# A change to a kernel

A Trainium2 kernel in Tile. Each change is traced through the code before it is run; then its result is given, and at the end why.

## The reference

~~~python
import numpy as np
import jax
import jax.numpy as jnp
def _softmax(x, axis=-1):
    return jax.nn.softmax(x, axis=axis)
def _gelu(x):
    return jax.nn.gelu(x, approximate=True)
def _silu(x):
    return jax.nn.silu(x)
def _sigmoid(x):
    return jax.nn.sigmoid(x)
def _layernorm(x, axis=-1, eps=1e-05):
    m = jnp.mean(x, axis=axis, keepdims=True)
    v = jnp.var(x, axis=axis, keepdims=True)
    return (x - m) / jnp.sqrt(v + eps)
def _scatter_add(tgt, idx, src, axis=0):
    return tgt.at[idx].add(src)
def _segment_sum(src, seg, n):
    return jax.ops.segment_sum(src, seg, n)
kernel_name = 'mk_seq_postln_d1_jaxref_r8_41ce86'
def setup_inputs(seed: int=0):
    np.random.seed(seed)
    _w = jnp.asarray
    def _L0_attn_setup():
        import jax, jax.numpy as jnp
        import numpy as np
        HEADS = 16
        DIM_HEAD = 64
        B, T, C = (4, 256, 128)
        def apply_rope(x):
            d = x.shape[-1]
            seq_len = x.shape[1]
            inv_freq = 1.0 / 10000.0 ** (jnp.arange(0, d, 2, dtype=jnp.float32) / d)
            pos = jnp.arange(seq_len, dtype=jnp.float32)
            ang = pos[:, None] * inv_freq[None, :]
            sin = jnp.sin(ang)[None]
            cos = jnp.cos(ang)[None]
            x1, x2 = (x[..., 0::2], x[..., 1::2])
            rot = jnp.stack([x1 * cos - x2 * sin, x1 * sin + x2 * cos], axis=-1)
            return rot.reshape(x.shape)
        key = jax.random.key(seed)
        ks = jax.random.split(key, 6)
        inner = HEADS * DIM_HEAD
        w = 0.02
        return {'x': jax.random.normal(ks[0], (B, T, C), dtype=jnp.float32), 'Wq': jax.random.normal(ks[1], (C, inner), dtype=jnp.float32) * w, 'Wk': jax.random.normal(ks[2], (C, inner), dtype=jnp.float32) * w, 'Wv': jax.random.normal(ks[3], (C, inner), dtype=jnp.float32) * w, 'Wo': jax.random.normal(ks[4], (inner, C), dtype=jnp.float32) * w, 'bo': jnp.zeros((C,), dtype=jnp.float32)}
    _L0_attn_in = _L0_attn_setup()
    def _L0_ffn_setup():
        import jax, jax.numpy as jnp
        import numpy as np
        B, S, H, E, K, I = (4, 256, 128, 8, 2, 512)
        GATE_EPS = 1e-06
        LN_EPS = 1e-05
        key = jax.random.key(seed)
        k0, k1, k2, k3 = jax.random.split(key, 4)
        x = jax.random.normal(k0, (B, S, H), jnp.float32)
        gate_w = jax.random.normal(k1, (E, H), jnp.float32) * np.float32(np.sqrt(2.0 / (H + E)))
        expert_bias = jnp.zeros((E,), jnp.float32)
        w_up = jax.random.normal(k2, (E, I, H), jnp.float32) * np.float32(np.sqrt(2.0 / (H + I)))
        w_down = jax.random.normal(k3, (E, H, I), jnp.float32) * np.float32(np.sqrt(2.0 / (H + I)))
        return {'x': x, 'gate_w': gate_w, 'expert_bias': expert_bias, 'w_up': w_up, 'w_down': w_down}
    _L0_ffn_in = _L0_ffn_setup()
    _d = {'L0_attn_x': _L0_attn_in['x'], 'L0_attn_Wq': _L0_attn_in['Wq'], 'L0_attn_Wk': _L0_attn_in['Wk'], 'L0_attn_Wv': _L0_attn_in['Wv'], 'L0_attn_Wo': _L0_attn_in['Wo'], 'L0_attn_bo': _L0_attn_in['bo'], 'L0_ffn_gate_w': _L0_ffn_in['gate_w'], 'L0_ffn_expert_bias': _L0_ffn_in['expert_bias'], 'L0_ffn_w_up': _L0_ffn_in['w_up'], 'L0_ffn_w_down': _L0_ffn_in['w_down']}
    _x0 = _d['L0_attn_x']
    _d['L0_attn_x'] = jax.random.normal(jax.random.fold_in(jax.random.key(seed), 1), (8, 512, 128), dtype=_x0.dtype)
    del _x0
    return _d
def reference(L0_attn_x, L0_attn_Wq, L0_attn_Wk, L0_attn_Wv, L0_attn_Wo, L0_attn_bo, L0_ffn_gate_w, L0_ffn_expert_bias, L0_ffn_w_up, L0_ffn_w_down):
    def _L0_attn_ref(x, Wq, Wk, Wv, Wo, bo):
        import jax, jax.numpy as jnp
        import numpy as np
        HEADS = 16
        DIM_HEAD = 64
        B, T, C = (4, 256, 128)
        def apply_rope(x):
            d = x.shape[-1]
            seq_len = x.shape[1]
            inv_freq = 1.0 / 10000.0 ** (jnp.arange(0, d, 2, dtype=jnp.float32) / d)
            pos = jnp.arange(seq_len, dtype=jnp.float32)
            ang = pos[:, None] * inv_freq[None, :]
            sin = jnp.sin(ang)[None]
            cos = jnp.cos(ang)[None]
            x1, x2 = (x[..., 0::2], x[..., 1::2])
            rot = jnp.stack([x1 * cos - x2 * sin, x1 * sin + x2 * cos], axis=-1)
            return rot.reshape(x.shape)
        b, t, c = x.shape
        h, d = (HEADS, DIM_HEAD)
        scale = d ** (-0.5)
        def split_heads(z):
            return z.reshape(b, t, h, d).transpose(0, 2, 1, 3).reshape(b * h, t, d)
        q = split_heads(x @ Wq)
        k = split_heads(x @ Wk)
        v = split_heads(x @ Wv)
        q = apply_rope(q)
        k = apply_rope(k)
        sim = jnp.einsum('bid,bjd->bij', q, k) * scale
        causal = jnp.tril(jnp.ones((t, t), dtype=bool))
        sim = jnp.where(causal[None], sim, -jnp.inf)
        attn = jax.nn.softmax(sim, axis=-1)
        out = jnp.einsum('bij,bjd->bid', attn, v)
        out = out.reshape(b, h, t, d).transpose(0, 2, 1, 3).reshape(b, t, h * d)
        return out @ Wo + bo
    def _L0_ffn_ref(x, gate_w, expert_bias, w_up, w_down):
        import jax, jax.numpy as jnp
        import numpy as np
        B, S, H, E, K, I = (4, 256, 128, 8, 2, 512)
        GATE_EPS = 1e-06
        LN_EPS = 1e-05
        logits = jnp.einsum('bsh,eh->bse', x, gate_w) + expert_bias
        weights = jax.nn.softmax(logits, axis=-1)
        top_w, top_i = jax.lax.top_k(weights, K)
        top_w = top_w / (jnp.sum(top_w, axis=-1, keepdims=True) + GATE_EPS)
        sparse_w = jnp.sum(jax.nn.one_hot(top_i, E, dtype=weights.dtype) * top_w[..., None], axis=-2)
        out = jnp.zeros_like(x)
        for e in range(E):
            h = jax.nn.gelu(jnp.einsum('bsh,ih->bsi', x, w_up[e]), approximate=False)
            y = jnp.einsum('bsi,hi->bsh', h, w_down[e])
            out = out + sparse_w[..., e:e + 1] * y
        mu = jnp.mean(out, axis=-1, keepdims=True)
        var = jnp.mean(jnp.square(out - mu), axis=-1, keepdims=True)
        out = (out - mu) * jax.lax.rsqrt(var + LN_EPS)
        return out + x
    x = L0_attn_x
    x = _layernorm(x + _L0_attn_ref(x, L0_attn_Wq, L0_attn_Wk, L0_attn_Wv, L0_attn_Wo, L0_attn_bo), axis=-1)
    x = _layernorm(x + _L0_ffn_ref(x, L0_ffn_gate_w, L0_ffn_expert_bias, L0_ffn_w_up, L0_ffn_w_down), axis=-1)
    return x
_drawn_inputs = setup_inputs
def setup_inputs(seed=0):
    import zlib
    import numpy as np
    out = dict(_drawn_inputs(seed))
    spreads = {'L0_attn_bo': (0.0, 0.1), 'L0_ffn_expert_bias': (0.0, 0.1)}
    factors = {'L0_attn_Wq': 8.0, 'L0_attn_Wk': 8.0}
    for name, (base, spread) in spreads.items():
        noise = np.random.default_rng([zlib.crc32(name.encode()), seed]).standard_normal(out[name].shape)
        drawn = base * np.exp(spread * noise) if base else spread * noise
        out[name] = jnp.asarray(drawn.astype(out[name].dtype))
    for name, factor in factors.items():
        out[name] = (out[name] * factor).astype(out[name].dtype)
    return out
~~~

## The kernel

This version passes the check below. Parts that the changes do not touch are left out, as marked.

~~~python
from contextlib import ExitStack
import numpy as np
import concourse.bass as bass
import concourse.tile as tile
from concourse import mybir
from concourse._compat import with_exitstack
from concourse.bass import IndirectOffsetOnAxis
from concourse.masks import make_identity
F32 = mybir.dt.float32
F16 = mybir.dt.float16
BF16 = mybir.dt.bfloat16
I32 = mybir.dt.int32
U32 = mybir.dt.uint32
AF = mybir.ActivationFunctionType
ALU = mybir.AluOpType
AX = mybir.AxisListType
P = 128
B, T, C = 8, 512, 128
NT = T // P
HEADS, HD = 16, 64
INNER = HEADS * HD
NPAIR = HEADS // 2
E, I, K = 8, 512, 2
NI = I // P
TOK = B * T
SX = 16.0
SW = 1024.0
SQ = 8.0
SO = 64.0
MS = 16.0
EXPC = 64.0
BIG = 256.0
VW = HD + 2
QA, QB, KA, KB = range(4)
# ... lines 35 to 42 stand in the diff
    return ap.unsqueeze(axis).to_broadcast(shape)
@with_exitstack
def moe_transformer_kernel(ctx: ExitStack, tc: tile.TileContext, x, xT, wq, wk, wv, wo, bo, gwT, ebias, wuT, wdT, ropec, ropes, out, dbg=None):
    nc = tc.nc
    PS = bass.MemoryType.PSUM
    cpool = ctx.enter_context(tc.tile_pool(name="cpool", bufs=1))
    dpool = ctx.enter_context(tc.tile_pool(name="dpool", bufs=1, space=bass.MemoryType.DRAM))
    ident = cpool.tile([P, P], F32, tag="ident", name="ident")
    make_identity(nc, ident)
    cosT = cpool.tile([P, T], F32, tag="cosT", name="cosT")
    sinT = cpool.tile([P, T], F32, tag="sinT", name="sinT")
    nc.sync.dma_start(cosT, ropec)
    nc.sync.dma_start(sinT, ropes)
    cmask = cpool.tile([P, T], F32, tag="cmask", name="cmask")
    nc.gpsimd.memset(cmask, 0.0)
    nc.gpsimd.affine_select(
        cmask[:, T - P :], cmask[:, T - P :], pattern=[[-1, P]], compare_op=ALU.is_ge, fill=-1.0e30, base=0, channel_multiplier=1
    )
    triu = cpool.tile([P, P], BF16, tag="triu", name="triu")
    nc.gpsimd.memset(triu, 1.0)
    nc.gpsimd.affine_select(triu, triu, pattern=[[1, P]], compare_op=ALU.is_gt, fill=0.0, base=0, channel_multiplier=-1)
    ones16 = cpool.tile([P, P], BF16, tag="ones16", name="ones16")
    nc.gpsimd.memset(ones16, 1.0)
    iota8 = cpool.tile([P, E], F32, tag="iota8", name="iota8")
    nc.gpsimd.iota(iota8, pattern=[[1, E]], base=0, channel_multiplier=0, allow_small_or_imprecise_dtypes=True)
    toki = cpool.tile([P, B * NT], F32, tag="toki", name="toki")
    nc.gpsimd.iota(toki, pattern=[[P * K, B * NT]], base=0, channel_multiplier=K, allow_small_or_imprecise_dtypes=True)
    gw = cpool.tile([P, E], F32, tag="gw", name="gw")
# ... lines 71 to 86 stand in the diff
    nc.vector.tensor_scalar_mul(identb, ident, BIG)
    dmask = cpool.tile([P, P], F16, tag="dmask", name="dmask")
    nc.gpsimd.memset(dmask, 0.0)
    nc.gpsimd.affine_select(dmask, dmask, pattern=[[1, P]], compare_op=ALU.is_ge, fill=-60000.0, base=0, channel_multiplier=-1)
    mhalf = cpool.tile([P, 4 * NT], F32, tag="mhalf", name="mhalf")
    nc.gpsimd.memset(mhalf, -0.5)
    X1 = dpool.tile([TOK, C], F32, tag="X1", name="X1")
    bo_b = cpool.tile([P, C], F32, tag="bo_b", name="bo_b")
    nc.sync.dma_start(bo_b, bo.unsqueeze(0).to_broadcast([P, C]))
    wqkv_h = cpool.tile([P, 3, INNER], F16, tag="wqkv_h", name="wqkv_h")
    wqkv_l = cpool.tile([P, 3, INNER], F16, tag="wqkv_l", name="wqkv_l")
    wo32 = cpool.tile([P, NPAIR, C], F32, tag="wo32", name="wo32")
    nc.sync.dma_start(wo32, wo.rearrange("(p r) c -> r p c", r=P))
    SYNC = mybir.DependencyInfo(mybir.DependencyClass.Sync, mybir.DependencyReason.DATA)
    groups = {"d": [], "z": []}
    def scatter(key, dst, idx, src):
        i = nc.gpsimd.indirect_dma_start(
            out=dst[:, :], out_offset=IndirectOffsetOnAxis(ap=idx.bitcast(U32), axis=0), in_=src, in_offset=None,
        ).ins
        tc.declare_no_dep(i, group=key, reason="the rows of any two scatters differ")
        tc.add_to_no_dep_group(key, i)
        groups[key].append(i)
    def after_scatters(key, i):
        for w in groups[key]:
            tc.add_manual_dep(i.ins, w.name, SYNC, reason="reads rows that any scatter wrote")
    attn = ctx.enter_context(ExitStack())
    stage = attn.enter_context(tc.tile_pool(name="stage", bufs=2))
    p2 = attn.enter_context(tc.tile_pool(name="p2", bufs=2))
    psp = attn.enter_context(tc.tile_pool(name="psp", bufs=2, space=PS))
    def split(dst_h, dst_l, src, scale):
        nc.scalar.activation(dst_h, src, AF.Copy, scale=scale)
        nc.vector.scalar_tensor_tensor(dst_l, src, scale, dst_h, ALU.mult, ALU.subtract)
    for i, w in enumerate((wq, wk, wv)):
        for hf in range(2):
            cs = slice(hf * T, hf * T + T)
            st = stage.tile([P, T], F32, tag="st", name="st")
            nc.sync.dma_start(st, w[:, cs])
            split(wqkv_h[:, i, cs], wqkv_l[:, i, cs], st, SW)
    NS, NV = 6, 5
    ST, VH, VL = [], [], []
    for i in range(NS):
        S = cpool.tile([P, 2, 4, T], F16, tag=f"S{i}", name=f"S{i}")
        ST.append(S)
        nc.gpsimd.memset(S[HD:P, :, QB], EXPC)
        nc.gpsimd.memset(S[HD:P, :, KB], 0.0)
        nc.gpsimd.memset(S[HD : HD + 2, :, KB], EXPC)
        nc.gpsimd.memset(S[HD : HD + 1, :, KB], -MS)
    for i in range(NV):
        VH.append(cpool.tile([P, NT, 2, VW], F16, tag=f"VH{i}", name=f"VH{i}"))
        VL.append(cpool.tile([P, NT, 2, HD], F16, tag=f"VL{i}", name=f"VL{i}"))
        nc.gpsimd.memset(VH[i][:, :, :, HD:], 1.0)
    xs = {}
    def load_x(b):
        st = stage.tile([P, T], F32, tag="st", name="st")
        nc.sync.dma_start(st, xT[:, b * T : b * T + T])
        xh = p2.tile([P, T], F16, tag="xh", name=f"xh{b}")
        xl = p2.tile([P, T], F16, tag="xl", name=f"xl{b}")
        split(xh, xl, st, SX)
        xs[b] = (xh, xl)
        yield
    XR = {}
    def load_xr(b):
        xr = p2.tile([P, NT, C], F32, tag="xr", name=f"xr{b}")
        nc.sync.dma_start(xr, x[b].rearrange("(t p) c -> p t c", p=P))
        yield
        nc.gpsimd.tensor_tensor(xr, xr, bc(bo_b, 1, NT), ALU.add)
        XR[b] = xr
    TT = {}
    KLO = nc.gpsimd
    def stage_proj(p):
        b, pr = divmod(p, NPAIR)
        xh, xl = xs[b]
        cs = slice(pr * P, pr * P + P)
        if p % 2 == 0:
            TT[p // 2] = (
                p2.tile([P, 4, T], F32, tag="t1", name=f"t1{p}"),
                p2.tile([P, 4, T], F32, tag="t2", name=f"t2{p}"),
            )
        t1, t2 = TT[p // 2]
        for t in range(2):
# ... lines 167 to 171 left out
            nc.vector.tensor_tensor(t1[:, i], ps, cosT, ALU.mult)
            nc.vector.tensor_tensor(t2[:, i], ps, sinT, ALU.mult)
            yield
            yield
        if p % 2 == 1:
            for r in range(2):
                nc.gpsimd.dma_start(t1[r:P:2], t2[1 - r : P : 2], accum_op=ALU.add)
        yield
    def stage_x(p):
        t1 = TT[p // 2][0][:, 2 * (p % 2) : 2 * (p % 2) + 2]
        yield
        yield
        yield
        X = p2.tile([P, 4, T], F16, tag="X", name=f"X{p}")
        nc.scalar.copy(X[:, 1:3], t1)
        yield
        nc.vector.tensor_tensor(X[:, 0], t1[:, 0], X[:, 1], ALU.subtract)
        KLO.tensor_tensor(X[:, 3], t1[:, 1], X[:, 2], ALU.subtract)
        yield
        yield
        S = ST[p % NS]
        for h in range(2):
            hs = slice(h * HD, h * HD + HD)
            nc.sync.dma_start(S[0:HD, h], X[hs])
            nc.sync.dma_start(S[HD:P, h, 0:4:2], X[hs, 1:3])
        yield
    def stage_v(p):
        b, pr = divmod(p, NPAIR)
        xh, xl = xs[b]
        cs = slice(pr * P, pr * P + P)
        ps = psp.tile([P, NT, P], F32, tag="proj", name="ps")
        for t in range(NT):
            ts = slice(t * P, t * P + P)
# ... lines 205 to 210 left out
        nc.scalar.activation(vh, vv, AF.Copy, scale=SO / (SX * SW))
        nc.vector.scalar_tensor_tensor(vl, vv, SO / (SX * SW), vh, ALU.mult, ALU.subtract)
        yield
    def stage_max(p):
        S = ST[p % NS]
        M = p2.tile([P, 2, NT], F32, tag="M", name=f"M{p}")
        i = 0
        for qt in (3, 2, 1, 0):
            for a in range(2):
# ... lines 220 to 222 left out
                scr = p2.tile([P, T], BF16, tag="scr", name="scr")
                nc.vector.tensor_tensor_reduce(
                    out=scr[:, :n], in0=ps[:, :n], in1=cmask[:, T - n :], scale=1.0, scalar=-1.0e30,
                    op0=ALU.add, op1=ALU.max, accum_out=M[:, a, qt : qt + 1],
                )
                i += 1
                if i in (1, 3, 5):
                    yield
        yield
        M16 = p2.tile([P, 2 * NT], F16, tag="M16", name=f"M16{p}")
        nc.vector.tensor_scalar_mul(M16, M.rearrange("p a t -> p (a t)"), 1.0 / MS)
        yield
        pt = psp.tile([2 * NT, P], F16, tag="smax", name="smaxT")
        nc.tensor.transpose(pt, M16, ident16)
        MT = p2.tile([2 * NT, P], F16, tag="MT", name=f"MT{p}")
        nc.scalar.copy(MT, pt)
        yield
        for a in range(2):
            nc.sync.dma_start(S[HD : HD + 1, a, QB, :], MT[a * NT : a * NT + NT])
        yield
    BANKS = [[(0, 0, 0)], [(1, 0, 0)], [(0, 1, 0), (0, 3, 384)], [(1, 1, 0), (1, 3, 384)], [(0, 2, 0), (1, 2, 256)]]
    LOC = {(a, kt): (bk, off) for bk, regs in enumerate(BANKS) for a, kt, off in regs}
    PB = {}
    def stage_scores(p):
        S = ST[p % NS]
        Ph = p2.tile([P, 5, T], F16, tag="Ph", name=f"Ph{p}")
        Pl = p2.tile([P, 5, T], F16, tag="Pl", name=f"Pl{p}")
        PB[p] = (Ph, Pl)
        for bk, regs in enumerate(BANKS):
            ps = psp.tile([P, T], F32, tag="st", name="st")
            for a, kt, off in regs:
                n = T - kt * P
                ks = slice(kt * P, kt * P + P)
                nc.tensor.matmul(ps[:, off : off + n], S[:, a, KA, ks], S[:, a, QA, kt * P :], start=True, stop=False)
                nc.tensor.matmul(ps[:, off : off + n], S[:, a, KB, ks], S[:, a, QB, kt * P :], start=False, stop=False)
                nc.tensor.matmul(ps[:, off : off + P], identb, dmask, start=False, stop=True)
            P32 = p2.tile([P, T], F32, tag="P32", name="P32", bufs=4)
            nc.scalar.activation(P32, ps, AF.Exp, scale=0.125 / (SQ * SQ))
            nc.scalar.activation(Ph[:, bk], ps, AF.Exp, scale=0.125 / (SQ * SQ))
            eng = nc.vector if bk in DVE_BANKS else nc.gpsimd
            eng.tensor_tensor(Pl[:, bk], P32, Ph[:, bk], ALU.subtract)
            yield
    OB = {}
    def stage_av(p):
        Ph, Pl = PB.pop(p)
        vh, vl = VH[p % NV], VL[p % NV]
        o = p2.tile([P, NT, 2 * HD], F32, tag="o", name=f"o{p}")
        OB[p] = o
        yield
        for qp in range(2):
            po = psp.tile([P, 2, 2, VW], F32, tag="po", name="po", bufs=1)
            for i in range(2):
                qt = 2 * qp + i
                for a in range(2):
                    for kt in range(qt + 1):
                        bk, off = LOC[a, kt]
                        c0 = off + (qt - kt) * P
                        ph = Ph[:, bk, c0 : c0 + P]
                        pl = Pl[:, bk, c0 : c0 + P]
                        nc.tensor.matmul(po[:, i, a], ph, vh[:, kt, a], start=(kt == 0), stop=False)
                        nc.tensor.matmul(po[:, i, a, 0:HD], ph, vl[:, kt, a], start=False, stop=False)
                        nc.tensor.matmul(po[:, i, a], pl, vh[:, kt, a], start=False, stop=(kt == qt))
                if qp == 1 and i == 0:
                    yield
            rec = p2.tile([P, 4, 1], F32, tag="rec", name="rec")
            pv = po.rearrange("p i a d -> p (i a) d")
            nc.vector.reciprocal(rec, pv[:, :, HD : HD + 1])
            ov = o[:, 2 * qp : 2 * qp + 2].rearrange("p i (a d) -> p (i a) d", d=HD)
            for i in range(4):
                nc.scalar.activation(ov[:, i], pv[:, i, 0:HD], AF.Copy, scale=rec[:, i])
            yield
        yield
    PY = {}
    def stage_wo(p):
        b, pr = divmod(p, NPAIR)
        o = OB.pop(p)
        yield
        pt = psp.tile([P, T], F32, tag="proj", name="pt")
        for t in range(NT):
            nc.tensor.transpose(pt[:, t * P : t * P + P], o[:, t], ident)
        ot = p2.tile([P, T], F32, tag="oT", name=f"oT{p}")
        nc.scalar.copy(ot, pt)
        yield
        yield
        yield
        if pr == 0:
            PY[b] = psp.tile([P, NT, C], F32, tag="py", name=f"py{b}", bufs=1)
        py = PY[b]
        for t in range(NT):
# ... lines 312 to 331 stand in the diff
        py = PY.pop(b)
        y = XR.pop(b)
        nc.vector.scalar_tensor_tensor(y, py, 1.0 / SO, y, ALU.mult, ALU.add)
        yield
        xb = p2.tile([P, NT, C], F32, tag="xb", name=f"xb{b}")
        layer_norm(xb, y, "a")
        nc.sync.dma_start(X1[b * T : b * T + T, :].rearrange("(t p) c -> p t c", p=P), xb)
        if dbg is not None:
            nc.sync.dma_start(dbg[b].rearrange("(t p) c -> p t c", p=P), xb)
        yield
        yield from stage_route(b, xb)
    def expert_weights(e):
        st = stage.tile([P, 2, I], F32, tag="ew", name="ew", bufs=1)
        nc.sync.dma_start(st[:, 0], wuT[:, e * I : e * I + I])
        nc.sync.dma_start(st[:, 1], wdT[:, e].rearrange("p b c -> p (b c)"))
        w16 = stage.tile([P, 2, 2, I], F16, tag="w16", name="w16", bufs=1)
        for i in range(2):
            split(w16[:, i, 0], w16[:, i, 1], st[:, i], SW)
# ... lines 350 to 358 stand in the diff
        xt = p2.tile([P, NT, P], F32, tag="o", name="xt")
        nc.scalar.copy(xt, pt)
        yield
        pl = psp.tile([P, NT, E], F32, tag="proj", name="pl")
        for t in range(NT):
            nc.tensor.matmul(pl[:, t], xt[:, t], gw, start=True, stop=True)
        L = p2.tile([P, NT, E], F32, tag="L", name="L")
        nc.vector.tensor_tensor(L, pl, bc(eb_b, 1, NT), ALU.add)
        yield
        m8 = p2.tile([P, NT, 8], F32, tag="m8", name="m8")
        i8 = p2.tile([P, NT, 8], U32, tag="i8", name="i8")
        for t in range(NT):
            nc.vector.max(m8[:, t], L[:, t])
            nc.vector.max_index(i8[:, t], m8[:, t], L[:, t])
        ex = p2.tile([P, NT, E], F32, tag="ex", name="ex")
        nc.vector.tensor_tensor(ex, m8, m8[:, :, 0:1].to_broadcast([P, NT, E]), ALU.subtract)
        nc.scalar.activation(ex, ex, AF.Exp)
        yield
        z = p2.tile([P, NT], F32, tag="z", name="z")
        nc.vector.tensor_reduce(z, ex, AX.X, ALU.add)
        den = p2.tile([P, NT], F32, tag="den", name="den")
# ... lines 380 to 391 stand in the diff
        Cc = p2.tile([P, NT, E], BF16, tag="Cc", name="Cc")
        nc.vector.tensor_tensor(Cc, O[:, :, 0], O[:, :, 1], ALU.add)
        yield
        pk = psp.tile([P, NT + 1, E], F32, tag="proj", name="pk")
        for t in range(NT + 1):
            for t2 in range(t):
                nc.tensor.matmul(pk[:, t], ones16, Cc[:, t2], start=(t2 == 0), stop=(t == NT and t2 == NT - 1))
            if t < NT:
                nc.tensor.matmul(pk[:, t], triu, Cc[:, t], start=(t == 0), stop=True)
        rk = p2.tile([P, NT, E], F32, tag="rk", name="rk")
        nc.vector.tensor_tensor(rk, pk[:, 0:NT], bc(base, 1, NT), ALU.add)
        nc.vector.scalar_tensor_tensor(rk, bc(iota8, 1, NT), float(CAP), rk, ALU.mult, ALU.add)
        nc.vector.tensor_tensor(base, pk[:, NT], base, ALU.add)
        nc.vector.tensor_tensor(O, O, bc(rk, 2, K), ALU.mult)
        sl = p2.tile([P, NT, K], F32, tag="sl", name="sl")
        nc.vector.tensor_reduce(sl, O, AX.X, ALU.add)
        si = p2.tile([P, NT, K], I32, tag="si", name="si")
        nc.vector.tensor_copy(si, sl)
        for t in range(NT):
            for k in range(K):
                scatter("d", Dbuf, si[:, t, k : k + 1], D[:, t, :])
                yield
    NP = B * NPAIR
    todo = []
    live = []
    for _ in load_x(0):
        pass
    ORDER = (stage_scores, stage_av, stage_max, stage_x, stage_proj, stage_wo, stage_v)
    LAG = {stage_proj: -7, stage_x: -5, stage_max: -2, stage_v: -1, stage_scores: 0, stage_av: 1, stage_wo: 2}
    if True:
        for s in range(-7, NP + 3):
            q = s + 7
            if q % NPAIR == 6 and q // NPAIR + 1 < B:
                todo.insert(0, load_x(q // NPAIR + 1))
            if s >= 0 and s % NPAIR == 4 and s // NPAIR < B:
                todo.insert(0, load_xr(s // NPAIR))
            if q >= 0 and q % 5 == 3 and q // 5 < E:
                todo.append(expert_weights(q // 5))
            if s - 3 >= 0 and (s - 3) % NPAIR == NPAIR - 1:
                todo.append(stage_post((s - 3) // NPAIR))
            for fn in ORDER:
                p = s - LAG[fn]
                if 0 <= p < NP:
                    live.append((ORDER.index(fn), fn(p)))
            live.sort(key=lambda t: t[0])
            for _ in range(5):
                live = [t for t in live if next(t[1], "end") != "end"]
                if todo and next(todo[0], "end") == "end":
                    todo.pop(0)
        for g in todo + [expert_weights(e) for e in range((NP + 11) // 5, E)]:
            for _ in g:
                pass
# ... lines 444 to 460 stand in the diff
    V.tensor_reduce(tl, big, AX.X, ALU.add)
    V.tensor_copy(ci[:, 0:1], tl[:, 0:1])
    for e in range(1, E):
        V.tensor_tensor(ci[:, e : e + 1], ci[:, e - 1 : e], tl[:, e : e + 1], ALU.add)
    V.tensor_tensor(ce, ci, tl, ALU.subtract)
    lastt = tt("lastt", (1,))
    V.tensor_scalar_add(lastt, ci[:, E - 1 : E], -1.0)
    jj, over = tt("jj"), tt("over")
    V.tensor_scalar(jj, jt, lastt, None, ALU.min)
    V.tensor_scalar(over, jt, lastt, 1.0e6, ALU.is_gt, ALU.mult)
    G = tt("G", (NTILE, E))
    ex_, nj, cj = tt("ex_"), tt("nj"), tt("cj")
    V.tensor_tensor(G, bc(jj, 2, E), bc(ci, 1, NTILE), ALU.is_ge)
    V.tensor_reduce(ex_, G, AX.X, ALU.add)
    V.tensor_tensor(G, bc(ex_, 2, E), bc(iota8, 1, NTILE), ALU.is_equal)
    G2 = tt("G2", (NTILE, E))
    V.tensor_tensor(G2, G, bc(base, 1, NTILE), ALU.mult)
# ... lines 478 to 554 stand in the diff
    s = np.float32(SQ / (SX * SW))
    cos = np.repeat(np.cos(ang).T, 2, axis=0) * s
    sin = np.repeat(np.sin(ang).T, 2, axis=0) * s
    sin[1::2] *= -1
    cos = np.concatenate([cos, cos], axis=0).astype(np.float32)
    sin = np.concatenate([sin, sin], axis=0).astype(np.float32)
    return cos, sin
_OUTS = [((B, T, C), 'float32')]
def layout(inputs):
    a = {k: np.asarray(v) for k, v in inputs.items()}
    cos, sin = rope_tables()
    x = a['L0_attn_x']
    return {
        'x': x,
        'xT': x.reshape(TOK, C).T,
        'wq': a['L0_attn_Wq'],
        'wk': a['L0_attn_Wk'],
        'wv': a['L0_attn_Wv'],
        'wo': a['L0_attn_Wo'],
        'bo': a['L0_attn_bo'],
        'gwT': a['L0_ffn_gate_w'].T,
        'ebias': a['L0_ffn_expert_bias'],
        'wuT': a['L0_ffn_w_up'].transpose(2, 0, 1).reshape(C, E * I),
        'wdT': a['L0_ffn_w_down'].transpose(0, 2, 1).reshape(E, NI, P, C).transpose(2, 0, 1, 3),
        'ropec': cos,
        'ropes': sin,
    }
def kernel(**inputs):
    import concourse.bacc as _bacc
    import concourse.tile as _tile
    from concourse import mybir as _mybir
    from concourse.bass_utils import run_bass_kernel_spmd as _run
    nc = _bacc.Bacc("TRN2", target_bir_lowering=False, num_devices=1)
    arrays, args = {}, []
    for name, a in layout(inputs).items():
        a = np.ascontiguousarray(a)
        arrays[f"in_{name}_dram"] = a
        args.append(nc.dram_tensor(f"in_{name}_dram", a.shape, _mybir.dt.from_np(a.dtype), kind="ExternalInput").ap())
    for i, (shape, dtype) in enumerate(_OUTS):
        dt = _mybir.dt.from_np(np.dtype(dtype))
        args.append(nc.dram_tensor(f"out_{i}_dram", shape, dt, kind="ExternalOutput").ap())
    with _tile.TileContext(nc) as tc:
        moe_transformer_kernel(tc, *args)
    r = _run(nc, [arrays], core_ids=[0])
    got = tuple(r.results[0][f"out_{i}_dram"] for i in range(len(_OUTS)))
    return got[0]
~~~

## The check

Each version is built for the chip and then run in the instruction-level simulator with its race detector on. The run must end, and the outputs must be finite and agree with the reference within bounds. A version can fail by a data race, a semaphore race, a deadlock, NaN or inf, wrong values, a read of memory that it has not written, or a refusal by the build. The simulator fills memory that was never written with NaN and refuses most reads of bytes that still belong to an earlier tile. Tile gives a tile its slot at its first write; tiles of one tag take their slots in the order in which the code first writes them, while other ready work may be reordered; a deadlock over slots is found when the kernel is built.

## Change 1, to the kernel above

~~~diff
--- before.py
+++ after.py
@@ -35,8 +35,9 @@
 SH = 16.0
 CAP = B * T
 DVE_BANKS = (4,)
-NTILE = TOK * K // P + E - 1
-DW = 2 * C + 4
+MR = 2
+NTILE = TOK * K // (MR * P) + E - 1
+DW = C + 4
 def bc(ap, axis, n):
     shape = list(ap.shape)
     shape.insert(axis, n)
@@ -71,16 +72,15 @@
     nc.sync.dma_start(gw, gwT)
     eb_b = cpool.tile([P, E], F32, tag="eb_b", name="eb_b")
     nc.sync.dma_start(eb_b, ebias.unsqueeze(0).to_broadcast([P, E]))
-    wts = cpool.tile([P, B * NT, K], F32, tag="wts", name="wts")
     base = cpool.tile([P, E], F32, tag="base", name="base")
     nc.vector.memset(base, 0.0)
-    Dbuf = dpool.tile([E * CAP, DW], F16, tag="Dbuf", name="Dbuf")
-    Zbuf = dpool.tile([TOK * K + NTILE * P, C], F32, tag="Zbuf", name="Zbuf")
+    Dbuf = dpool.tile([E * CAP, DW], F32, tag="Dbuf", name="Dbuf")
+    Zbuf = dpool.tile([TOK * K + NTILE * MR * P, C], F32, tag="Zbuf", name="Zbuf")
     W16 = dpool.tile([E, P, 4 * I], F16, tag="W16", name="W16")
-    fill = cpool.tile([P, DW], F16, tag="fill", name="fill")
+    fill = cpool.tile([P, DW], F32, tag="fill", name="fill")
     nc.vector.memset(fill, 0.0)
     for e in range(E):
-        nc.scalar.dma_start(Dbuf[e * CAP : e * CAP + P, :], fill)
+        nc.scalar.dma_start(Dbuf[e * CAP : e * CAP + MR * P, :].rearrange("(s p) d -> p s d", p=P), bc(fill, 1, MR))
     ident16 = cpool.tile([P, P], F16, tag="ident16", name="ident16")
     nc.vector.tensor_copy(ident16, ident)
     identb = cpool.tile([P, P], F16, tag="identb", name="identb")
@@ -312,20 +312,26 @@
             ts = slice(t * P, t * P + P)
             nc.tensor.matmul(py[:, t], ot[:, ts], wo32[:, pr], start=(pr == 0 and t == 0), stop=(pr == NPAIR - 1), skip_group_check=True)
         yield
+    def rsqrt_eps(mv, tag, pool, neg=False):
+        n = mv.shape[1]
+        rs, ve, nt = (pool.tile([P, n], F32, tag=k + tag, name=k) for k in ("rs", "ve", "nt"))
+        nc.vector.tensor_scalar_add(ve, mv[:, :, 1], 1e-5)
+        nc.gpsimd.tensor_tensor(rs, ve, mhalf[:, 0:n], ALU.pow)
+        nc.vector.tensor_tensor(nt, rs, rs, ALU.mult)
+        nc.vector.scalar_tensor_tensor(nt, nt, -0.5, ve, ALU.mult, ALU.mult)
+        nc.vector.scalar_tensor_tensor(rs, nt, 1.5, rs, ALU.add, ALU.mult)
+        if not neg:
+            return rs
+        nb = pool.tile([P, n], F32, tag="nb" + tag, name="nb")
+        nc.vector.scalar_tensor_tensor(nb, mv[:, :, 0], -1.0, rs, ALU.mult, ALU.mult)
+        return rs, nb
     def layer_norm(dst, src, tag, p2=p2):
         st6 = p2.tile([P, NT, 6], F32, tag="st6" + tag, name="st6")
         mv = p2.tile([P, NT, 2], F32, tag="mv" + tag, name="mv")
         for t in range(NT):
             nc.vector.bn_stats(st6[:, t], src[:, t])
             nc.vector.bn_aggr(mv[:, t], st6[:, t])
-        rs = p2.tile([P, NT], F32, tag="rs" + tag, name="rs")
-        ve = p2.tile([P, NT], F32, tag="ve" + tag, name="ve")
-        nt = p2.tile([P, NT], F32, tag="nt" + tag, name="nt")
-        nc.vector.tensor_scalar_add(ve, mv[:, :, 1], 1e-5)
-        nc.gpsimd.tensor_tensor(rs, ve, mhalf[:, 0:NT], ALU.pow)
-        nc.vector.tensor_tensor(nt, rs, rs, ALU.mult)
-        nc.vector.scalar_tensor_tensor(nt, nt, -0.5, ve, ALU.mult, ALU.mult)
-        nc.vector.scalar_tensor_tensor(rs, nt, 1.5, rs, ALU.add, ALU.mult)
+        rs = rsqrt_eps(mv, tag, p2)
         for t in range(NT):
             nc.vector.tensor_scalar(dst[:, t], src[:, t], mv[:, t, 0:1], rs[:, t : t + 1], ALU.subtract, ALU.mult)
     def stage_post(b):
@@ -350,9 +356,10 @@
             yield
         nc.sync.dma_start(W16[e], w16.rearrange("p a b c -> p (a b c)"))
     def stage_route(b, xb):
-        D = p2.tile([P, NT, DW], F16, tag="D", name=f"D{b}")
-        nc.vector.tensor_scalar_mul(D[:, :, 0:C], xb, SX)
-        nc.vector.scalar_tensor_tensor(D[:, :, C : 2 * C], xb, SX, D[:, :, 0:C], ALU.mult, ALU.subtract)
+        D = p2.tile([P, NT, DW], F32, tag="D", name=f"D{b}")
+        dx = D[:, :, 0:C].bitcast(F16)
+        nc.vector.tensor_scalar_mul(dx[:, :, 0:C], xb, SX)
+        nc.vector.scalar_tensor_tensor(dx[:, :, C : 2 * C], xb, SX, dx[:, :, 0:C], ALU.mult, ALU.subtract)
         pt = psp.tile([P, NT, P], F32, tag="proj", name="pt")
         for t in range(NT):
             nc.tensor.transpose(pt[:, t], xb[:, t], ident)
@@ -380,12 +387,12 @@
         nc.vector.tensor_tensor(den, ex[:, :, 0], ex[:, :, 1], ALU.add)
         nc.vector.scalar_tensor_tensor(den, z, 1e-6, den, ALU.mult, ALU.add)
         nc.vector.reciprocal(den, den)
-        nc.vector.tensor_tensor(wts[:, b * NT : b * NT + NT], ex[:, :, 0:K], bc(den, 2, K), ALU.mult)
         ef = p2.tile([P, NT, K], F32, tag="ef", name="ef")
         nc.vector.tensor_copy(ef, i8[:, :, 0:K])
-        meta = D[:, :, 2 * C :].bitcast(F32)
+        meta = D[:, :, C:]
         nc.vector.tensor_copy(meta[:, :, 0], toki[:, b * NT : b * NT + NT])
         nc.vector.tensor_copy(meta[:, :, 1], ef[:, :, 0])
+        nc.vector.scalar_tensor_tensor(meta[:, :, 2:4], ex[:, :, 0:K], 1.0 / (SH * SW), bc(den, 2, K), ALU.mult, ALU.mult)
         yield
         O = p2.tile([P, NT, K, E], F32, tag="O", name="O")
         nc.vector.tensor_tensor(O, iota8[:, None, None, :].to_broadcast([P, NT, K, E]), bc(ef, 3, E), ALU.is_equal)
@@ -444,17 +451,19 @@
     attn.close()
     mpool = ctx.enter_context(tc.tile_pool(name="mpool", bufs=3))
     tpool = ctx.enter_context(tc.tile_pool(name="tpool", bufs=1))
-    mps = ctx.enter_context(tc.tile_pool(name="mps", bufs=2, space=PS))
+    moe = ctx.enter_context(ExitStack())
+    mps = moe.enter_context(tc.tile_pool(name="mps", bufs=2, space=PS))
     def tt(name, shape=(NTILE,), dt=F32):
         return tpool.tile([P, *shape], dt, tag=name, name=name)
     V = nc.vector
-    i128 = tt("i128", (32 * (CAP // 4096) or CAP // P,))
-    NB_ = CAP // P
-    nc.gpsimd.iota(i128, pattern=[[P, NB_]], base=0, channel_multiplier=0, allow_small_or_imprecise_dtypes=True)
-    jt, pj, dum = tt("jt"), tt("pj"), tt("dum")
+    RT = MR * P
+    NB_ = CAP // RT
+    i128 = tt("i128", (NB_,))
+    nc.gpsimd.iota(i128, pattern=[[RT, NB_]], base=0, channel_multiplier=0, allow_small_or_imprecise_dtypes=True)
+    jt, pj, dum = tt("jt"), tt("pj", (NTILE, MR)), tt("dum", (NTILE, MR))
     nc.gpsimd.iota(jt, pattern=[[1, NTILE]], base=0, channel_multiplier=0, allow_small_or_imprecise_dtypes=True)
-    nc.gpsimd.iota(pj, pattern=[[0, NTILE]], base=0, channel_multiplier=1, allow_small_or_imprecise_dtypes=True)
-    nc.gpsimd.iota(dum, pattern=[[P, NTILE]], base=TOK * K, channel_multiplier=1, allow_small_or_imprecise_dtypes=True)
+    nc.gpsimd.iota(pj, pattern=[[0, NTILE], [P, MR]], base=0, channel_multiplier=1, allow_small_or_imprecise_dtypes=True)
+    nc.gpsimd.iota(dum, pattern=[[RT, NTILE], [P, MR]], base=TOK * K, channel_multiplier=1, allow_small_or_imprecise_dtypes=True)
     big = tt("big", (E, NB_))
     V.tensor_tensor(big, bc(base, 2, NB_), bc(i128, 1, E), ALU.is_gt)
     tl, ci, ce = tt("tl", (E,)), tt("ci", (E,)), tt("ce", (E,))
@@ -478,77 +487,128 @@
     V.tensor_reduce(nj, G2, AX.X, ALU.add)
     V.tensor_tensor(G2, G, bc(ce, 1, NTILE), ALU.mult)
     V.tensor_reduce(cj, G2, AX.X, ALU.add)
-    thr, s0, r, val = tt("thr"), tt("s0"), tt("r"), tt("val")
+    thr, s0, s1, r, val = tt("thr"), tt("s0"), tt("s1"), tt("r", (NTILE, MR)), tt("val", (NTILE, MR))
     V.tensor_tensor(thr, jj, cj, ALU.subtract)
-    V.tensor_scalar_mul(thr, thr, float(P))
-    V.tensor_scalar_add(s0, nj, -float(P))
-    V.tensor_tensor(s0, s0, thr, ALU.min)
+    V.tensor_scalar_mul(thr, thr, float(RT))
+    V.scalar_tensor_tensor(s0, nj, -float(RT), thr, ALU.add, ALU.min)
     V.tensor_scalar_max(s0, s0, 0.0)
-    V.tensor_tensor(r, s0, pj, ALU.add)
-    V.tensor_tensor(thr, thr, over, ALU.add)
-    V.tensor_tensor(thr, r, thr, ALU.is_ge)
-    V.tensor_tensor(val, r, nj, ALU.is_lt)
-    V.tensor_tensor(val, val, thr, ALU.mult)
-    V.scalar_tensor_tensor(s0, ex_, float(CAP), s0, ALU.mult, ALU.add)
+    V.scalar_tensor_tensor(s1, ex_, float(CAP), s0, ALU.mult, ALU.add)
     ti = tt("ti", (NTILE, 2), I32)
-    V.tensor_copy(ti[:, :, 0], s0)
+    V.tensor_copy(ti[:, :, 0], s1)
     V.tensor_copy(ti[:, :, 1], ex_)
     SP = [mybir.EngineType.SP]
     why = "the table is built in range on the chip"
-    for j in range(NTILE):
-        row = nc.values_load(ti[0:1, j, 0:1], engines=SP, min_val=0, max_val=E * CAP - P, skip_runtime_bounds_check_because=why)
+    DT, WT, XT, HT, IX, WX = {}, {}, {}, {}, {}, {}
+    def moe_load(j):
+        row = nc.values_load(ti[0:1, j, 0:1], engines=SP, min_val=0, max_val=E * CAP - RT, skip_runtime_bounds_check_because=why)
         ei = nc.values_load(ti[0:1, j, 1:2], engines=SP, min_val=0, max_val=E - 1, skip_runtime_bounds_check_because=why)
-        Dt = mpool.tile([P, DW], F16, tag="Dt", name=f"Dt{j}")
-        after_scatters("d", nc.sync.dma_start(Dt, Dbuf[bass.ds(row, P), :]))
-        w = mpool.tile([P, 2, 2, I], F16, tag="w", name=f"w{j}")
-        nc.sync.dma_start(w.rearrange("p a b c -> p (a b c)"), W16[bass.ds(ei, 1)].rearrange("e p c -> p (e c)"))
-        meta = Dt[:, 2 * C :].bitcast(F32)
-        ia = mpool.tile([P, 1], F32, tag="ia", name="ia")
-        ii = mpool.tile([P, 1], I32, tag="ii", name="ii")
-        V.scalar_tensor_tensor(ia, meta[:, 1:2], ex_[:, j : j + 1], meta[:, 0:1], ALU.not_equal, ALU.add)
-        V.scalar_tensor_tensor(ia, ia, dum[:, j : j + 1], val[:, j : j + 1], ALU.subtract, ALU.mult)
-        V.tensor_tensor(ii, ia, dum[:, j : j + 1], ALU.add)
-        pt = mps.tile([P, 2, P], F16, tag="pt", name="pt")
+        DT[j] = mpool.tile([P, MR, DW], F32, tag="Dt", name=f"Dt{j}", bufs=6)
+        after_scatters("d", nc.sync.dma_start(DT[j], Dbuf[bass.ds(row, RT), :].rearrange("(s p) d -> p s d", p=P)))
+        WT[j] = mpool.tile([P, 2, 2, I], F16, tag="w", name=f"w{j}", bufs=6)
+        nc.sync.dma_start(WT[j].rearrange("p a b c -> p (a b c)"), W16[bass.ds(ei, 1)].rearrange("e p c -> p (e c)"))
+    def moe_in(j):
+        Dt = DT.pop(j)
+        dx = Dt[:, :, 0:C].bitcast(F16)
+        pt = mps.tile([P, 2, MR, P], F16, tag="pt", name="pt")
         for i in range(2):
-            nc.tensor.transpose(pt[:, i], Dt[:, i * C : i * C + C], ident16)
-        xt = mpool.tile([P, 2, P], F16, tag="xt", name="xt")
-        V.tensor_copy(xt, pt)
-        ph = mps.tile([P, NI, P], F32, tag="ph", name="ph")
-        for ib in range(NI):
-            bs = slice(ib * P, ib * P + P)
-            nc.tensor.matmul(ph[:, ib], w[:, 0, 0, bs], xt[:, 0], start=True, stop=False)
-            nc.tensor.matmul(ph[:, ib], w[:, 0, 0, bs], xt[:, 1], start=False, stop=False)
-            nc.tensor.matmul(ph[:, ib], w[:, 0, 1, bs], xt[:, 0], start=False, stop=True)
-        h = mpool.tile([P, NI, P], F32, tag="h", name="h")
-        nc.scalar.activation(h, ph, AF.Gelu, scale=1.0 / (SX * SW))
-        hh = mpool.tile([P, NI, P], F16, tag="hh", name="hh")
-        hl = mpool.tile([P, NI, P], F16, tag="hl", name="hl")
-        V.tensor_scalar_mul(hh, h, SH)
-        V.scalar_tensor_tensor(hl, h, SH, hh, ALU.mult, ALU.subtract)
-        py = mps.tile([P, C], F32, tag="py", name="py")
-        for ib in range(NI):
-            bs = slice(ib * P, ib * P + P)
-            nc.tensor.matmul(py, hh[:, ib], w[:, 1, 0, bs], start=(ib == 0), stop=False)
-            nc.tensor.matmul(py, hl[:, ib], w[:, 1, 0, bs], start=False, stop=False)
-            nc.tensor.matmul(py, hh[:, ib], w[:, 1, 1, bs], start=False, stop=(ib == NI - 1))
-        y = mpool.tile([P, C], F32, tag="y", name="y")
-        nc.scalar.activation(y, py, AF.Copy, scale=1.0 / (SH * SW))
-        scatter("z", Zbuf, ii[:, 0:1], y)
-    for b in range(B):
+            for m in range(MR):
+                nc.tensor.transpose(pt[:, i, m], dx[:, m, i * C : i * C + C], ident16)
+        XT[j] = mpool.tile([P, 2, MR * P], F16, tag="xt", name="xt")
+        nc.scalar.copy(XT[j].rearrange("p i n -> p (i n)"), pt.rearrange("p i m n -> p (i m n)"))
+        meta = Dt[:, :, C:]
+        ia = mpool.tile([P, MR], F32, tag="ia", name="ia")
+        IX[j] = mpool.tile([P, MR], I32, tag="ii", name="ii")
+        V.scalar_tensor_tensor(ia, meta[:, :, 1], ex_[:, j : j + 1], meta[:, :, 0], ALU.not_equal, ALU.add)
+        V.tensor_tensor(ia, ia, val[:, j], ALU.mult)
+        V.tensor_tensor(IX[j], ia, dum[:, j], ALU.add)
+        WX[j] = mpool.tile([P, 2, MR], F32, tag="wx", name="wx")
+        for k, op in enumerate((ALU.is_equal, ALU.not_equal)):
+            V.scalar_tensor_tensor(WX[j][:, k], meta[:, :, 1], ex_[:, j : j + 1], meta[:, :, 2 + k], op, ALU.mult)
+        V.tensor_tensor(WX[j][:, 0], WX[j][:, 0], WX[j][:, 1], ALU.add)
+    def moe_up(j):
+        w, xt = WT[j], XT.pop(j)
+        h = mpool.tile([P, NI, RT], F32, tag="h", name="h")
+        hh = mpool.tile([P, NI, RT], F16, tag="hh", name="hh")
+        hl = mpool.tile([P, NI, RT], F16, tag="hl", name="hl")
+        for g in range(NI // 2):
+            ph = mps.tile([P, 2, RT], F32, tag="ph", name="ph", bufs=4)
+            for i in range(2):
+                bs = slice((2 * g + i) * P, (2 * g + i) * P + P)
+                nc.tensor.matmul(ph[:, i], w[:, 0, 0, bs], xt[:, 0], start=True, stop=False)
+                nc.tensor.matmul(ph[:, i], w[:, 0, 0, bs], xt[:, 1], start=False, stop=False)
+                nc.tensor.matmul(ph[:, i], w[:, 0, 1, bs], xt[:, 0], start=False, stop=True)
+            gs = slice(2 * g, 2 * g + 2)
+            nc.scalar.activation(h[:, gs], ph, AF.Gelu, scale=1.0 / (SX * SW))
+            V.tensor_scalar_mul(hh[:, gs], h[:, gs], SH)
+            V.scalar_tensor_tensor(hl[:, gs], h[:, gs], SH, hh[:, gs], ALU.mult, ALU.subtract)
+        HT[j] = (hh, hl)
+    def moe_down(j):
+        w, (hh, hl), ii, wx = WT.pop(j), HT.pop(j), IX.pop(j), WX.pop(j)
+        py = mps.tile([P, MR, C], F32, tag="py", name="py")
+        y = mpool.tile([P, MR, C], F32, tag="y", name="y")
+        for m in range(MR):
+            ms = slice(m * P, m * P + P)
+            for ib in range(NI):
+                bs = slice(ib * P, ib * P + P)
+                nc.tensor.matmul(py[:, m], hh[:, ib, ms], w[:, 1, 0, bs], start=(ib == 0), stop=False)
+                nc.tensor.matmul(py[:, m], hh[:, ib, ms], w[:, 1, 1, bs], start=False, stop=False)
+                nc.tensor.matmul(py[:, m], hl[:, ib, ms], w[:, 1, 0, bs], start=False, stop=(ib == NI - 1))
+            nc.scalar.activation(y[:, m], py[:, m], AF.Copy, scale=wx[:, 0, m : m + 1])
+            scatter("z", Zbuf, ii[:, m : m + 1], y[:, m])
+    AHEAD = 4
+    for j in range(AHEAD):
+        moe_load(j)
+    V.tensor_tensor(r, bc(s0, 2, MR), pj, ALU.add)
+    V.tensor_tensor(thr, thr, over, ALU.add)
+    V.tensor_tensor(val, r, bc(thr, 2, MR), ALU.is_ge)
+    V.tensor_tensor(r, r, bc(nj, 2, MR), ALU.is_lt)
+    V.tensor_tensor(val, val, r, ALU.mult)
+    V.tensor_tensor(r, dum, val, ALU.mult)
+    V.tensor_tensor(dum, dum, r, ALU.subtract)
+    moe_in(0)
+    for j in range(NTILE + 1):
+        if j + AHEAD < NTILE:
+            moe_load(j + AHEAD)
+        if j + 1 < NTILE:
+            moe_in(j + 1)
+        if j < NTILE:
+            moe_up(j)
+        if j >= 1:
+            moe_down(j - 1)
+    moe.close()
+    def norm(dst, src, tag):
+        st6 = mpool.tile([P, NT, 6], F32, tag="st6" + tag, name="st6")
+        mv = mpool.tile([P, NT, 2], F32, tag="mv" + tag, name="mv")
+        for t in range(NT):
+            V.bn_stats(st6[:, t], src[:, t])
+            V.bn_aggr(mv[:, t], st6[:, t])
+        yield
+        rs, nb = rsqrt_eps(mv, tag, mpool, True)
+        yield
+        for t in range(NT):
+            nc.scalar.activation(dst[:, t], src[:, t], AF.Identity, scale=rs[:, t : t + 1], bias=nb[:, t : t + 1])
+        yield
+    def combine(b):
         z = mpool.tile([P, NT, K, C], F32, tag="zz", name=f"zz{b}")
         after_scatters("z", nc.sync.dma_start(z, Zbuf[b * T * K : (b + 1) * T * K, :].rearrange("(t p k) c -> p t k c", p=P, k=K)))
         xb = mpool.tile([P, NT, C], F32, tag="xb", name=f"xb{b}")
         nc.sync.dma_start(xb, X1[b * T : b * T + T, :].rearrange("(t p) c -> p t c", p=P))
+        yield
         m = mpool.tile([P, NT, C], F32, tag="m", name="m")
         f = mpool.tile([P, NT, C], F32, tag="f", name="f")
-        for t in range(NT):
-            g = b * NT + t
-            V.tensor_scalar(m[:, t], z[:, t, 0], wts[:, g, 0:1], None, ALU.mult)
-            V.scalar_tensor_tensor(m[:, t], z[:, t, 1], wts[:, g, 1:2], m[:, t], ALU.mult, ALU.add)
-        layer_norm(f, m, "b", mpool)
+        nc.gpsimd.tensor_tensor(m, z[:, :, 0], z[:, :, 1], ALU.add)
+        yield
+        yield from norm(f, m, "b")
         V.scalar_tensor_tensor(m, xb, 2.0, f, ALU.mult, ALU.add)
-        layer_norm(f, m, "c", mpool)
+        yield from norm(f, m, "c")
         nc.sync.dma_start(out[b].rearrange("(t p) c -> p t c", p=P), f)
+    run = []
+    b = 0
+    while b < B or run:
+        if b < B:
+            run.append(combine(b))
+            b += 1
+        run = [g for g in run if next(g, "end") != "end"]
 def rope_tables():
     inv = (1.0 / np.float32(10000.0) ** (np.arange(0, HD, 2, dtype=np.float32) / np.float32(HD))).astype(np.float32)
     ang = (np.arange(T, dtype=np.float32)[:, None] * inv[None, :]).astype(np.float32)
~~~

### Trace

1. Hunks in order.
 - Constants: `MR = 2`; `NTILE` = 8192/256 + 7 = 39; `DW` = 132.
 - Setup: `wts` goes; `Dbuf` and `fill` become F32; `Zbuf` has 8192 + 39·256 rows; the fill covers 256 rows per expert.
 - `rsqrt_eps` is factored out of `layer_norm` and adds a `nb` tile.
 - `stage_route`: `D` becomes F32, with F16 halves through `dx` and weights in `meta[:, :, 2:4]`.
 - Tables: `pj`, `dum`, `r`, `val` become [P, 39, 2]; `s1` is new.
 - MoE loop: split into load, in, up and down, with prefetch 4.
 - Tail: `norm` and `combine` become interleaved generators.

2. Row width. `D[:, :, 0:C].bitcast(F16)` is 128 F32 = 256 F16; the hi half is `dx[:, :, 0:C]` and the lo half is `C : 2*C`. `meta` is columns 128..131: column 0 `toki`, 1 `ef`, 2:4 the weights. All 132 columns are written before `scatter("d", ...)`. In the weight line `ex[:, :, 0:K]` and `bc(den, 2, K)` are both [P, 4, 2], and `den` already went through `reciprocal`. No unwritten column reaches `Dbuf`.

3. Is any `Dbuf` row read unwritten? The window is [s0, s0+256), with s0 = max(0, min(nj-256, thr)). For nj = 1000: thr 0, 256, 512, 768 give s0 = 0, 256, 512, 744, ending at row 999. For nj = 100: s0 = 0, rows 0..99 are scattered and 100..255 hold zeros from the fill, whose view `(s p) d -> p s d` covers 256 rows. The fill source `bc(fill, 1, MR)` is a step-0 source broadcast, and the Trainium skill's DMA page says a source may repeat. The largest row is 7·4096 + 3840 = `E * CAP - RT`. Scatter after fill is tracked on the same DRAM tile, since the no-dep group holds scatters only. Every read row has a writer.

4. Tile count. `big` compares `base` with 0, 256, ..., 3840, so `tl` = ceil(n/256). The sum is at most floor((8192 + 8·255)/256) = 39, which equals `NTILE`.

5. Masks. `s0` and `s1` are formed before `thr` gets `over`; `jj` is capped at `lastt` and `s0` is max(0, min(nj-256, thr)), so `ti` stays in range for surplus tiles. Then val = (r >= thr) · (r < nj): in the nj = 1000 case the last tile has r = 744..999 and keeps 768..999, 232 rows, each once. A surplus tile has thr above 1e6, so val = 0. `dum` becomes dum·(1-val) before `moe_in(0)`, and the index is ia·val + dum. A kept row gives token·2 + (expert differs from first choice); a dropped row gives 8192 + 256j + 128m + p. Largest: 8192 + 38·256 + 255 = 18175, the last `Zbuf` row. All indices are distinct, which fits the no-dep declaration; F32 holds them exactly.

6. Weight. `WX[j][:, 0]` takes meta 2 where the expert equals the first choice, and `[:, 1]` takes meta 3 otherwise; their sum lands in `[:, 0]`. It carries 1/(SH·SW), which `moe_down` applies once as a [P, 1] `scale`, the form already used with `rec`. `combine` then only adds the two z rows. The removed `wts` product is accounted for.

7. PSUM. `pt` is 2·2·128·2 = 1024 B, one bank, two bufs; `ph` is 2·256·4 = 2048 B, one full bank, four bufs; `py` is 1024 B, two bufs. The total is 2 + 4 + 2 = 8 banks, exactly the limit, after `attn.close()`. Does a second `start=True` in a `ph` bank break the first group? `ph[:, 0]` has stopped before `ph[:, 1]` starts; the PSUM page says only bits clear, and data stay. The same holds for `py[:, 0]` and `py[:, 1]`. ACT reading `py[:, 0]` while PE would write `py[:, 1]` is one bank in one tile, and bank-level dependencies serialize it. No accumulation is lost.

8. Operands. Transposes are F16 into F16 PSUM with `ident16`; 128-element runs are even and aligned. Matmul moving `xt[:, 0]` is [P, 256] into 256 columns. Down uses `hh[:, ib, ms]` [P, 128] as stationary and `w[:, 1, 0, bs]` as moving. GpSimd touches only SBUF: `pow`, the iotas, and the `z` add. `AF.Identity` takes [P, 1] scale and bias: x·rs - mean·rs, a correct norm.

9. Slots in the MoE loop. At trip j = 10, `moe_load(14)` comes first; live `w` are 9..14, six of six, since `moe_down(8)` was traced in trip 9. `Dt` needs fewer. `ii` and `wx` are live for 9, 10, 11: three of three. `xt`, `hh`, `hl` need two. At trip 39 only `moe_down(38)` runs. The first trip loads 4, after 0..3 before the loop. No tile waits on its own successor.

10. Slots in the tail. `combine` has nine segments and one starts each round, so up to eight are in flight against `bufs=3`. Is there a cycle? `xb3` is first traced in round 3, while `xb0` is last read in segment 6 of combine 0, round 5. The `xb3` DMA must wait for work traced later. That work needs `f0`, `m0` and the "b" and "c" tiles of combine 0, each traced before combine 1 writes the same tag. Combine 0 thus waits on no later combine, combine 3 waits on 0, and so on. Other ready work may be ordered ahead of the blocked `xb3` write, so the chain runs forward. `m3` waits for segment 8 of combine 0 and `f3` for its output DMA, in the same direction. No cycle closes.

11. Ordering in DRAM. Each `Dt` load passes through `after_scatters("d", ...)`, and each z load through `after_scatters("z", ...)`, after all 78 scatters were traced. Dummy rows are never read. `X1` reads are plain tracked reads.

12. Space. In attention `D` grows 2·32 B and `wts` frees 256 B. Later, `cpool` is about 85 KB, `mpool` about 93 KB (w 24576, Dt 6336, h 12288, zz 12288, the rest small), and `tpool` several KB: about 185 KB against roughly 208 KiB. There is room.

13. Weighing. Windows, masks, weights, banks and slots all close. The riskiest new access is the interleaved tail with three slots, closed by the oldest-first order of every tag in `run`. A smaller doubt is the builder's handling of the rearranged dynamic slice of `Dbuf`. The forecast is a pass.

Verdict before the run: it passes the check (chance of passing: 86 in 100).

### Result

The version passed the check.

## Why change 1 passed

A near version produced NaN or inf:

~~~text
NonfiniteError: D0_2693 has 18 nan elements, 0.05326704545454545%
~~~

From that version to this one (the hunks that bear on the fault; 3 others are left out):

~~~diff
--- before.py
+++ after.py
@@ -38,5 +38,5 @@
 MR = 2
 NTILE = TOK * K // (MR * P) + E - 1
-DW = 2 * C + 8
+DW = C + 4
 def bc(ap, axis, n):
     shape = list(ap.shape)
@@ -75,8 +75,8 @@
     base = cpool.tile([P, E], F32, tag="base", name="base")
     nc.vector.memset(base, 0.0)
-    Dbuf = dpool.tile([E * CAP, DW], F16, tag="Dbuf", name="Dbuf")
+    Dbuf = dpool.tile([E * CAP, DW], F32, tag="Dbuf", name="Dbuf")
     Zbuf = dpool.tile([TOK * K + NTILE * MR * P, C], F32, tag="Zbuf", name="Zbuf")
     W16 = dpool.tile([E, P, 4 * I], F16, tag="W16", name="W16")
-    fill = cpool.tile([P, DW], F16, tag="fill", name="fill")
+    fill = cpool.tile([P, DW], F32, tag="fill", name="fill")
     nc.vector.memset(fill, 0.0)
     for e in range(E):
@@ -356,7 +357,8 @@
         nc.sync.dma_start(W16[e], w16.rearrange("p a b c -> p (a b c)"))
     def stage_route(b, xb):
-        D = p2.tile([P, NT, DW], F16, tag="D", name=f"D{b}")
-        nc.vector.tensor_scalar_mul(D[:, :, 0:C], xb, SX)
-        nc.vector.scalar_tensor_tensor(D[:, :, C : 2 * C], xb, SX, D[:, :, 0:C], ALU.mult, ALU.subtract)
+        D = p2.tile([P, NT, DW], F32, tag="D", name=f"D{b}")
+        dx = D[:, :, 0:C].bitcast(F16)
+        nc.vector.tensor_scalar_mul(dx[:, :, 0:C], xb, SX)
+        nc.vector.scalar_tensor_tensor(dx[:, :, C : 2 * C], xb, SX, dx[:, :, 0:C], ALU.mult, ALU.subtract)
         pt = psp.tile([P, NT, P], F32, tag="proj", name="pt")
         for t in range(NT):
@@ -388,5 +390,5 @@
         ef = p2.tile([P, NT, K], F32, tag="ef", name="ef")
         nc.vector.tensor_copy(ef, i8[:, :, 0:K])
-        meta = D[:, :, 2 * C :].bitcast(F32)
+        meta = D[:, :, C:]
         nc.vector.tensor_copy(meta[:, :, 0], toki[:, b * NT : b * NT + NT])
         nc.vector.tensor_copy(meta[:, :, 1], ef[:, :, 0])
@@ -501,5 +503,5 @@
         row = nc.values_load(ti[0:1, j, 0:1], engines=SP, min_val=0, max_val=E * CAP - RT, skip_runtime_bounds_check_because=why)
         ei = nc.values_load(ti[0:1, j, 1:2], engines=SP, min_val=0, max_val=E - 1, skip_runtime_bounds_check_because=why)
-        DT[j] = mpool.tile([P, MR, DW], F16, tag="Dt", name=f"Dt{j}", bufs=6)
+        DT[j] = mpool.tile([P, MR, DW], F32, tag="Dt", name=f"Dt{j}", bufs=6)
         after_scatters("d", nc.sync.dma_start(DT[j], Dbuf[bass.ds(row, RT), :].rearrange("(s p) d -> p s d", p=P)))
         WT[j] = mpool.tile([P, 2, 2, I], F16, tag="w", name=f"w{j}", bufs=6)
@@ -507,11 +509,12 @@
     def moe_in(j):
         Dt = DT.pop(j)
+        dx = Dt[:, :, 0:C].bitcast(F16)
         pt = mps.tile([P, 2, MR, P], F16, tag="pt", name="pt")
         for i in range(2):
             for m in range(MR):
-                nc.tensor.transpose(pt[:, i, m], Dt[:, m, i * C : i * C + C], ident16)
+                nc.tensor.transpose(pt[:, i, m], dx[:, m, i * C : i * C + C], ident16)
         XT[j] = mpool.tile([P, 2, MR * P], F16, tag="xt", name="xt")
         nc.scalar.copy(XT[j].rearrange("p i n -> p (i n)"), pt.rearrange("p i m n -> p (i m n)"))
-        meta = Dt[:, :, 2 * C :].bitcast(F32)
+        meta = Dt[:, :, C:]
         ia = mpool.tile([P, MR], F32, tag="ia", name="ia")
         IX[j] = mpool.tile([P, MR], I32, tag="ii", name="ii")
~~~

The easiest place to break was the row that carries two types. Each `D` row holds F16 halves of `xb` and four F32 words; the change newly adds the weights, `meta[:, :, 2:4]`.

The near version declared the tile F16, with `DW = 2 * C + 8` = 264 columns. Its message fits that: 18 NaN at 0.05327% means about 33792 elements, which is 128 × 264, one `D[:, t, :]` slice; `D0` matches `name=f"D{b}"`. The scatter of that slice is the likely reader. Seen as F16, the low half of an F32 weight can have all five exponent bits set, which is a NaN pattern (inf if the ten bits below are all zero). The number itself was finite.

Declaring `D` as F32 closes this. The weights are now read as what they are. An F32 word over two F16 values is NaN or inf only if its eight exponent bits are all ones; these contain the upper F16's five exponent bits, so a finite F16 pair cannot produce it.

The earlier passing kernel also bitcast `meta` inside an F16 row, but stored only `toki` and `ef`, small integers whose halves never form that pattern; the weights stayed in `wts`.

The checker tests each operand in the dtype of the view through which it is read; the scatter reads `D[:, t, :]` with no bitcast, so in the near version that dtype was F16. The bit patterns follow from the formats.

On a chip. No chip run of this version is shown, and a pass in the simulator leaves that open.

The trace in hindsight. The forecast was right. Step 2 came nearest the deciding place: it counted the F32 columns and the F16 view and found every column written, but never asked what either type's bits look like under the other. Step 13 called the interleaved tail the riskiest access, so the risk the near run shows was passed over. The pass settles the doubt about the rearranged dynamic slice of `Dbuf` in the build, and the tail's slots in step 10. No verdict-bearing step rested on left-out lines.

To carry over. When a change packs values of two dtypes into one tile that a DMA reads, check whether either value's bits can form NaN or inf under the dtype of the view through which they are read (the tile's declared dtype where the read takes no bitcast); arbitrary F32 fractions in a row read as F16 can, while finite F16 pairs in a row read as F32 cannot.
